# A change to a kernel

A Trainium2 kernel in raw Bass. Each change is traced through the code before it is run; then its result is given, and at the end why.

## The inputs

The reference program's inputs, by name, type and shape:

~~~text
x: float32 [4, 512, 256]
ctx_1024: float32 [4, 512, 256]
g_xattn: float32 [2]
g_ffn: float32 [2]
L0_ffn_gate_w: float32 [32, 256]
L0_ffn_expert_gate: float32 [32, 128, 256]
L0_ffn_expert_up: float32 [32, 128, 256]
L0_ffn_expert_down: float32 [32, 256, 128]
L0_ffn_shared_gate_w: float32 [128, 256]
L0_ffn_shared_up_w: float32 [128, 256]
L0_ffn_shared_down_w: float32 [256, 128]
L1_xattn_w_sim: float32 [768]
L1_xattn_b_sim: float32 [1]
L1_xattn_W_qv: float32 [1024, 256]
L1_xattn_b_qv: float32 [256]
L1_ffn_gate_w: float32 [8, 256]
L1_ffn_gate_bias: float32 [8]
L1_ffn_w1: float32 [8, 256, 256]
L1_ffn_w3: float32 [8, 256, 256]
L1_ffn_w2: float32 [8, 256, 256]
L1_ffn_sw1: float32 [512, 256]
L1_ffn_sw3: float32 [512, 256]
L1_ffn_sw2: float32 [256, 512]
~~~

## The kernel

This version passes the check below. Parts that the changes do not touch are left out, as marked.

~~~python
from contextlib import ExitStack
import concourse.bass as bass
from concourse import mybir
P = 128
BATCH, SEQ, DIM = 4, 512, 256
TOKENS = BATCH * SEQ
TILES = TOKENS // P
TPB = SEQ // P
CH = DIM // P
HEADS, HD = 16, 16
PAIRS = HEADS // 2
BAND = 64
WIN = P + 2 * BAND
# ... lines 14 to 20 left out
EPS = 1e-5
FF = 128
UNITS = TILES * PAIRS
WCOLS = 2 * CH * FF + DIM
E0, TOP0, GROUPS0, TOPG0 = 32, 8, 8, 4
E1, TOP1 = 8, 2
SH0, SH1 = 1, 4
SLOTS = P
BLOCKS = ((TOKENS * TOP0 - E0) // SLOTS + E0, (TOKENS * TOP1 - E1) // SLOTS + E1)
# ... lines 30 to 32 left out
XG_RING, Y_RING, W_RING = 8, 3, 4
FIRST, PFIRST = (0, BLOCKS[0]), (0, PAIRED[0])
ALU = mybir.AluOpType
ACT = mybir.ActivationFunctionType
AX_X = mybir.AxisListType.X
# ... lines 38 to 41 left out
U32 = mybir.dt.uint32
I32 = mybir.dt.int32
RMAX = bass.bass_isa.ReduceOp.max
RADD = bass.bass_isa.ReduceOp.add
# ... lines 46 to 49 left out
def gated_xattn_moe_kernel(nc, x_in, kt_in, v_in, ctx_in, ctxt_in, consts_in, gates_in, rw0_in, w0_in,
                           wsim_in, w1row_in, bsim_in, wqv_in, bqv_in, rw1_in, rbias1_in, w1_in, out):
    ctx = ExitStack()
    with ctx:
        def sb(name, shape, dt, scope=ctx):
            return scope.enter_context(nc.sbuf_tensor(name, shape, dt))
        def sem(name):
            return ctx.enter_context(nc.semaphore(name))
        bank = [ctx.enter_context(nc.psum_tensor(f"bank{i}", [P, 512], F32)) for i in range(8)]
        x = sb("x", [P, TILES, DIM], F32)
        consts = sb("consts", [P, P + 2 + TPB * WIN], F32)
        ident = consts[:, 0:P]
# ... lines 62 to 64 left out
        tg = sb("tg", [P, 4], F32)
        stats = sb("stats", [P, TILES, 6], F32)
        meanvar = sb("meanvar", [P, TILES, 2], F32)
# ... lines 68 to 73 stand in the diff
        kst = sb("kst", [P, PAIRS, KCOLS], F32R, a0)
        kraw = sb("kraw", [P, 2, 896], F32, a0)
        khl0 = sb("khl0", [P, 2, 2, P + WIN], F32R, a0)
# ... lines 77 to 93 left out
        xn = sb("xn", [P, TILES, DIM], F32)
# ... lines 95 to 102 left out
        before = sb("before", [P, P], BF16)
        ones = sb("ones", [P, P], BF16)
        slot_of = sb("slot_of", [P, TILES, 8], U32)
# ... lines 106 to 165 left out
        a1 = ExitStack()
        yg0 = sb("yg0", [P, Y_TILES, TOP0, DIM], F32, a1)
        craw = sb("craw", [P, 2, CH, SEQ], F32, a1)
        traw = sb("traw", [P, 2, TPB, DIM], F32, a1)
        enc = sb("enc", [P, CH, SEQ], F32, a1)
        aenc = sb("aenc", [P, CH, SEQ], F32, a1)
        prob1 = sb("prob1", [P, TPB, SEQ], F32, a1)
        p1t = sb("p1t", [P, TPB, SEQ], F32, a1)
        hq = sb("hq", [P, CH, SEQ], F32, a1)
        prod = sb("prod", [P, CH, SEQ], F32, a1)
        wqv = sb("wqv", [P, 4 * CH, DIM], F32, a1)
        w14 = sb("w14", [P, CH, DIM], F32, a1)
# ... lines 178 to 184 stand in the diff
        nm1 = sb("nm1", [P, TPB], F32, a1)
        den1 = sb("den1", [P, TPB], F32, a1)
# ... lines 187 to 199 stand in the diff
        s_bandf = sem("band_loaded")
        s_gates = sem("gates_loaded")
        s_x = [sem(f"x_loaded{b}") for b in range(BATCH)]
        s_kraw = sem("kraw_loaded")
        s_vraw = [sem(f"vraw_loaded{i}") for i in range(2)]
        s_tg = sem("tanh_ready")
# ... lines 206 to 212 stand in the diff
        s_kst0 = s_yst = [sem(f"stored{g}_") for g in range(4)]
        s_kst = {i: sem(f"k_stacked{i}") for i in (1, 2)}
        s_va = sem("v_parts_act")
# ... lines 216 to 232 left out
        LEFT = {
# ... lines 234 to 236 left out
            "xn": 4,
# ... lines 238 to 269 left out
        class Moe:
            def __init__(self, n):
                self.n = {k: n * v for k, v in LEFT.items()}
                self.rs = sem(f"route_step{n}")
                self.wload = [sem(f"w_loaded_{i}_{n}") for i in range(2)]
# ... lines 275 to 277 left out
                self.xn = own["xn"]
# ... lines 279 to 305 left out
                self.brow = own["brow"]
                self.exp = own["exp"]
                self.rows = own["rows"]
# ... lines 309 to 315 stand in the diff
        s_xtl = sem("slots_copied")
        s_sye = sem("s_y_scaled")
        s_sw = sem("expert_loaded")
        s_xg = [sem(f"gathered_{i}_") for i in range(XG_RING)]
        s_yg = [sem(f"y_gathered_{i}_") for i in range(Y_TILES)]
# ... lines 321 to 339 left out
        def q_transpose(pe, t, h, par, to):
            pe.wait_ge(s_ql, t + 1)
            for j in range(4):
                src = f32(qn[:, par, 4 * h + j].rearrange("p a b -> p (a b)"))
                mm = pe.transpose(to[:, j * P:(j + 1) * P], src, ident)
            mm.then_inc(s_tq, 1)
        def attention_tensor(pe):
# ... lines 347 to 349 left out
            def step(t, k, par, last):
                u = 8 * t + k
                if not last:
# ... lines 353 to 366 left out
                    for hh in range(2):
                        ks = kst[:, k, 128 * t:128 * t + WIN] if isinstance(t, int) else kst[:, k, bass.ds(128 * t, WIN)]
                        mm = pe.matmul(sp[:, hh * WIN:(hh + 1) * WIN], qm[:, par, hh, k, :], ks,
                                       start=False, stop=True, skip_group_check=True)
                    mm.then_inc(s_s, 1)
# ... lines 372 to 374 left out
                if late(u, 3) and not (isinstance(u, int) and u - 3 >= UNITS):
# ... lines 376 to 378 left out
                    for hh in range(2):
                        for kb in range(2):
                            mm = pe.transpose(bank[2 + (k + 1) % 2][:, hh * WIN + kb * P:hh * WIN + kb * P + P],
                                              prob[:, (k + 1) % 4, hh, kb * P:(kb + 1) * P], ident)
                    mm.then_inc(s_pt, 1)
                if late(u, 5):
# ... lines 385 to 393 left out
                    for hh in range(2):
# ... lines 395 to 397 left out
                        for kb in range(2):
# ... lines 399 to 402 left out
                            for part in (pth, ptl):
                                mm = pe.matmul(o, part[:, (k + 3) % 4, hh, kb * P:(kb + 1) * P], vv,
                                               start=(n == 0), stop=(n == 3))
                                n += 1
                    mm.then_inc(s_pv, 1)
# ... lines 408 to 574 left out
        def attention_pool(pool):
# ... lines 576 to 581 left out
            def q_mask(t, par, h):
# ... lines 583 to 586 left out
                for hh in range(2):
                    m = head_mask[:, hh:hh + 1].unsqueeze(2).broadcast_to([P, 4, P])
                    nc.gpsimd.tensor_tensor(qm[:, par, hh, pairs], f32(qst[:, pairs, :]), m, ALU.mult).then_inc(s_qm, 1)
            def x_update(t, h):
                n = 2 * t + h
                pool.wait_ge(s_o, 2 * n + 2)
                nc.gpsimd.tensor_tensor(rdeng[:, h, :], rden[:, h, :], tg[:, 0:1].broadcast_to([P, PAIRS]),
                                        ALU.mult).then_inc(s_rr, 1)
                pool.wait_ge(s_rr, n + 1)
                nc.gpsimd.tensor_tensor(osum[:, h], osum[:, h],
                                        rdeng[:, h, :].unsqueeze(2).broadcast_to([P, PAIRS, HD]),
                                        ALU.mult).then_inc(s_os, 1)
# ... lines 599 to 603 left out
                nc.gpsimd.tensor_tensor(xt, xt, osum[:, h].rearrange("p a b -> p (a b)"), ALU.add).then_inc(s_xa, 1)
# ... lines 605 to 622 left out
            nc.gpsimd.tensor_copy(identb[:, :], ident).then_inc(s_identb, 1)
# ... lines 624 to 628 left out
            for b in range(1, BATCH):
# ... lines 630 to 640 left out
            ln_rsqrt(pool, 1, 0)
            ln_rsqrt(pool, 1, 1)
            x_update(TILES - 1, 1)
            ln_rsqrt(pool, 1, 2)
        def ln_stats(dve, n, b):
# ... lines 646 to 649 left out
            op.then_inc(s_ln[n], 1)
            dve.wait_ge(s_ln[n], 2 * b + 1)
            for t in range(TPB * b, TPB * b + TPB):
                op = nc.vector.bn_aggr(meanvar[:, t, :], stats[:, t, :])
            op.then_inc(s_ln[n], 1)
        def ln_rsqrt(pool, n, b):
            ts = slice(TPB * b, TPB * b + TPB)
            pool.wait_ge(s_ln[n], 2 * b + 2)
# ... lines 658 to 665 stand in the diff
            op.then_inc(ready, 1)
        X_BANKS = ((0, 2), (1, 3), (6, 7), (6, 7))
        def x_transposes(pe, m, b):
            pe.wait_ge(m.xn, m.n["xn"] + b + 1)
            if b == 3:
                pe.wait_ge(m.xl, m.n["xl"] + 2 * b)
            for c in range(CH):
                for j in range(TPB):
                    mm = pe.transpose(bank[X_BANKS[b][c]][:, j * P:(j + 1) * P],
                                      xn[:, TPB * b + j, c * P:(c + 1) * P], ident)
                mm.then_inc(m.tr, 1)
# ... lines 677 to 681 left out
        def x_low(dve, m, b):
            for c in range(CH):
                dve.wait_ge(m.xh, m.n["xh"] + 2 * b + c + 1)
                cols = slice(b * SEQ, (b + 1) * SEQ)
                nc.vector.tensor_tensor(xl[:, c, cols], bank[X_BANKS[b][c]][:, :], f32(xh[:, c, cols]),
                                        ALU.subtract).then_inc(m.xl, 1)
        def moe_tensor(pe, L, m, nb):
# ... lines 689 to 691 left out
            def logits(b):
# ... lines 693 to 698 left out
                for c in range(CH):
                    for wp in range(2):
                        for xp in (xh, xl):
                            mm = pe.matmul(bank[4][0:ne, :], rwhl[:, c, wp * ne:(wp + 1) * ne],
                                           xp[:, c, b * SEQ:(b + 1) * SEQ], start=(n == 0), stop=(n == 7))
                            n += 1
                mm.then_inc(m.lt, 1)
            def logits_by_token(b):
                pe.wait_ge(m.ltc, m.n["ltc"] + b + 1)
                for j in range(TPB):
                    t = TPB * b + j
                    mm = pe.transpose(bank[5][:, t * ne:(t + 1) * ne], lgt[0:ne, b % 2, j * P:(j + 1) * P],
                                      ident[0:ne, 0:ne])
                mm.then_inc(m.lg, 1)
            def gate_up(v, b, par):
# ... lines 714 to 718 left out
                for half, ready in ((0, m.gate), (1, m.up)):
# ... lines 720 to 723 left out
                    for c in range(CH):
                        w = slice((CH * half + c) * FF, (CH * half + c + 1) * FF)
                        for wp, xp in ((wh, xh), (wh, xl), (wl, xh)):
                            mm = pe.matmul(o[:, :], wp[:, par, w], xp[:, c, b * SEQ:(b + 1) * SEQ],
                                           start=(n == 0), stop=(n == 5))
                            n += 1
                    mm.then_inc(ready, 1)
            def down(v, b, par):
                vp = b % 2
                if v == 1:
                    pe.wait_ge(m.xl, m.n["xl"] + 2 * BATCH)
# ... lines 735 to 737 left out
                for j in range(TPB):
                    o = bank[6 + j // 2][:, (j % 2) * DIM:(j % 2 + 1) * DIM]
                    n = 0
                    for hp, wp in ((hidh, wh), (hidh, wl), (hidl, wh)):
                        mm = pe.matmul(o, hp[:, vp, j * P:(j + 1) * P], wp[:, par, 2 * CH * FF:WCOLS],
                                       start=(n == 0), stop=(n == 2))
                        n += 1
                mm.then_inc(m.y, 1)
            def ranks():
# ... lines 747 to 755 left out
                for t in range(TILES):
                    mm = pe.matmul(bank[5][:, 0:ne], ones[:, :], mask[:, t, 0:ne], start=(t == 0),
                                   stop=(t == TILES - 1))
                mm.then_inc(m.rank, 1)
            def table(tiles):
                for t in tiles:
                    pe.wait_ge(m.hots, m.n["hots"] + t + 1)
                    for j in range(top):
                        mm = pe.matmul(bank[5][:, P:P + cols], hot_tok[:, t % 2, :, j], hot_hi[:, t % 2, 0:cols, j],
# ... lines 765 to 814 left out
        def sparse_tensor(pe, L, m):
            first, blocks, halves = FIRST[L], BLOCKS[L], 1 + L
            slot = {}
            def slots_transposed(i):
# ... lines 819 to 821 left out
                for c in range(CH):
                    mm = pe.transpose(bank[i % 2][:, c * P:(c + 1) * P], xg[:, (first + i) % XG_RING, c * P:(c + 1) * P],
                                      ident)
                mm.then_inc(s_xt, 1)
            def gate_up(k):
# ... lines 827 to 830 left out
                for c in range(CH):
                    w = sw[:, bass.ds(slot[i] + u, 1), 0:2 * CH * FF].rearrange("p a (h c f) -> p (a h) c f", h=2, c=CH)
                    mm = pe.matmul(bank[2 + k % 2][:, 0:2 * FF], xgt[:, i % 3, c * P:(c + 1) * P], w[:, :, c, :],
# ... lines 834 to 869 left out
        def moe_scalar(act, L, m, nb, route):
# ... lines 871 to 927 left out
            for v in range(4, 4 * nb):
# ... lines 929 to 931 left out
                if v % 4 == 2 and v // 4 + 1 < nb:
                    weights_hi(v // 4 + 1, (v // 4 + 1) % 2, 16 * ((v // 4 + 1) // 2 + 1))
        def sparse_scalar(act, L, m):
            first, blocks, halves = FIRST[L], BLOCKS[L], 1 + L
            def silu(k):
                act.wait_ge(s_sgate, UNITS + first + k + 1)
                if k >= 2:
                    act.wait_ge(s_sh, UNITS + first + k - 1)
                nc.scalar.activation(ssil[:, k % 2, :], bank[2 + k % 2][:, 0:FF], ACT.Silu).then_inc(s_ssil, 1)
            def y_scaled(i, e):
                q = PFIRST[L] + i // 2
                act.wait_ge(s_sy, UNITS + first + halves * (i + 1))
                if i % 2 == 0 and q >= Y_RING:
                    act.wait_ge(s_yst[q % Y_RING], 64 + 16 * (q // Y_RING))
                nc.scalar.activation(ysb[:, q % Y_RING, i % 2, :], bank[6 + i % 2][:, 0:DIM], ACT.Copy,
                                     scale=xg[:, (first + i) % XG_RING, bass.ds(DIM + e, 1)]).then_inc(s_sye, 1)
            def store(q):
                n = min(2, blocks - 2 * q)
                act.wait_ge(s_sye, first + 2 * q + n)
# ... lines 951 to 954 left out
            for k in range(blocks * halves + 2):
# ... lines 956 to 961 left out
                if scaled:
                    if i % 2 == 0 and i:
                        store(i // 2 - 1)
# ... lines 965 to 971 stand in the diff
            def add(v):
                b = v % 4
                dve.wait_ge(m.y, m.n["y"] + v + 1)
                if v >= 4:
                    dve.wait_ge(m.acc, m.n["acc"] + v - 3)
                for j in range(TPB):
                    t = TPB * b + j
                    op = nc.vector.scalar_tensor_tensor(
                        out=x[:, t, :], in0=bank[6 + j // 2][:, (j % 2) * DIM:(j % 2 + 1) * DIM],
                        scalar=tg[:, 2 + L:3 + L], in1=x[:, t, :], op0=ALU.mult, op1=ALU.add)
                op.then_inc(m.acc, 1)
            def hidden(v):
# ... lines 984 to 988 left out
                nc.vector.tensor_tensor(hid[:, vp], sil[:, vp], bank[2 + vp][:, :], ALU.mult).then_inc(m.h, 1)
# ... lines 990 to 993 left out
            if L == 0:
                ln_norm(dve, n, 0, m.xn)
                ln_norm(dve, n, 1, m.xn)
# ... lines 997 to 999 left out
                                    ALU.subtract).then_inc(m.rlo, 1)
            if L == 0:
                ln_norm(dve, n, 2, m.xn)
# ... lines 1003 to 1008 stand in the diff
            hidden(1)
            x_low(dve, m, 3)
            hidden(2)
            first()
            if L == 0:
                for part in routing:
                    part()
                hidden(3)
                add(0)
                ranked()
                weights()
                add(1)
                hots(range(0, 4))
                add(2)
                hots(range(4, 8))
                add(3)
                hots(range(8, TILES))
                indices()
            else:
                add(0)
                add(1)
                parts = {4: routing[0:1], 5: routing[1:2], 6: routing[2:3], 8: (ranked,), 9: (weights,)}
                for v in range(3, 4 * nb):
# ... lines 1032 to 1036 left out
                    add(v - 1)
# ... lines 1038 to 1044 left out
        def sparse_vector(dve, L, m):
            first, blocks, halves = FIRST[L], BLOCKS[L], 1 + L
            def slots_copied(i):
                if L == 0:
                    dve.wait_ge(s_sw, dve.value_load(needed[0:1, i:i + 1], min_val=16, max_val=16 * E0))
                dve.wait_ge(s_xt, 2 * TILES + first + i + 1)
                if i >= 3:
                    dve.wait_ge(s_sgate, UNITS + first + halves * (i - 2))
                nc.vector.tensor_copy(xgt[:, i % 3, :], bank[i % 2][:, 0:CH * P]).then_inc(s_xtl, 1)
            def hidden(k):
                dve.wait_ge(s_ssil, UNITS + first + k + 1)
                if k >= 2:
                    dve.wait_ge(s_ht, UNITS + first + k - 1)
                nc.vector.tensor_tensor(shid[:, k % 2, :], ssil[:, k % 2, :], bank[2 + k % 2][:, FF:2 * FF],
                                        ALU.mult).then_inc(s_sh, 1)
            def hidden_copied(k):
                dve.wait_ge(s_ht, UNITS + first + k + 1)
                if k >= 2:
                    dve.wait_ge(s_sy, UNITS + first + k - 1)
# ... lines 1064 to 1075 left out
        def moe_pool(pool, L, m, nb):
# ... lines 1077 to 1079 left out
            def tables():
# ... lines 1081 to 1090 left out
                               allow_small_or_imprecise_dtypes=True).then_inc(s_tabs, 1)
                nc.gpsimd.memset(ones[:, :], 1.0)
                pool.wait_ge(s_tabs, 1)
# ... lines 1094 to 1100 stand in the diff
                low(1, 1)
            for v in range(min(8, 4 * nb)):
                if v == 7:
# ... lines 1104 to 1106 left out
            if nb > 3:
                low(3, 1)
        def sparse_pool(pool, L, m):
            pool.wait_ge(m.rows, m.n["rows"] + 16 * (BATCH + 1))
            pool.wait_ge(m.idx, m.n["idx"] + 1)
            first = FIRST[L]
            for i in range(BLOCKS[L]):
                if i >= XG_RING:
                    pool.wait_ge(s_sye, first + i - XG_RING + 1)
                nc.gpsimd.indirect_dma_start(
                    xg[:, (first + i) % XG_RING, 0:ROW[L]], None, rows[L],
                    bass.IndirectOffsetOnAxis(gather_idx[:, i:i + 1], 0)).then_inc(s_xg[(first + i) % XG_RING], 16)
        def y_slots_stored(pool, L, m):
            for r in range(Y_RING):
                pool.wait_ge(s_yst[r], 64 + 16 * len(range(r, PFIRST[L] + PAIRED[L], Y_RING)))
            pool.wait_ge(m.acc, m.n["acc"] + 4 * (SH0, SH1)[L])
        def y_gathered(pool, L, t, first=0, last=TOP0):
            yg = (yg0, yg1)[L]
            if t >= Y_TILES and first == 0:
                pool.wait_ge(s_ysum, TILES * L + t - Y_TILES + 1)
            for j in range(first, min(last, (TOP0, TOP1)[L])):
                nc.gpsimd.indirect_dma_start(
                    yg[:, t % Y_TILES, j, :], None, ybuf[L],
                    bass.IndirectOffsetOnAxis(slot_of[:, t, j:j + 1], 0)).then_inc(s_yg[t % Y_TILES], 16)
        def y_pair_added(dve, L, t):
            top, yg = (TOP0, TOP1)[L], (yg0, yg1)[L]
            n = top
            while n > 2:
                n //= 2
                for tt in (t, t + 1):
# ... lines 1137 to 1141 left out
                    nc.vector.tensor_tensor(yg[:, q, 0:n, :], yg[:, q, 0:n, :], yg[:, q, n:2 * n, :],
                                            ALU.add).then_inc(s_ytree, 1)
            for tt in (t, t + 1):
# ... lines 1145 to 1151 left out
                nc.vector.tensor_tensor(ysum[:, tt % 2, :], yg[:, q, 0, :], yg[:, q, 1, :], ALU.add).then_inc(s_ysum, 1)
            for tt in (t, t + 1):
                dve.wait_ge(s_ysum, TILES * L + tt + 1)
                nc.vector.tensor_tensor(x[:, tt, :], x[:, tt, :], ysum[:, tt % 2, :], ALU.add).then_inc(s_yadd, 1)
# ... lines 1156 to 1158 left out
        def moe_sync(sp, L, m, nb, w_in):
# ... lines 1160 to 1167 left out
            for b in range(BATCH):
                ts = slice(TPB * b, TPB * b + TPB)
                sp.wait_ge(m.xn, m.n["xn"] + b + 1)
                sp.dma_start(by_token[:, ts, 0:DIM], xn[:, ts, :]).then_inc(m.rows, 16)
# ... lines 1172 to 1178 left out
        def expert_load(sp, L, w_in, v):
            if v:
                sp.wait_ge(s_sw, 16 * (E0 * L + v))
            sp.dma_start(sw[:, v % W_RING], w_in[(SH0, SH1)[L] + v]).then_inc(s_sw, 16)
# ... lines 1183 to 1189 left out
        class Chain:
            def __init__(self, eng, s):
                self.eng, self.s, self.n = eng, s, 0
            def __call__(self, op):
                op.then_inc(self.s, 1)
                self.n += 1
                self.eng.wait_ge(self.s, self.n)
# ... lines 1197 to 1271 left out
        def route0_vector(dve, m):
            link = Chain(dve, m.rs)
            sg = sc[:, :, :].rearrange("p t (g k) -> p t g k", g=GROUPS0)
            def first():
                take_logits(dve, m, E0)
            def groups():
                dve.wait_ge(m.ra, m.n["ra"] + 1)
                link(nc.vector.tensor_reduce(gs[:, :, :], sg, AX_X, ALU.add))
            def candidates():
                link(nc.vector.tensor_tensor(msc[:, :, :].rearrange("p t (g k) -> p t g k", g=GROUPS0), sg,
                                             cmp[:, :, :].unsqueeze(3).broadcast_to([P, TILES, GROUPS0, E0 // GROUPS0]),
                                             ALU.mult))
                for t in range(TILES):
                    op = nc.vector.max(top8[:, t, :], msc[:, t, :])
                link(op)
            def chosen():
                for t in range(TILES):
                    op = nc.vector.match_replace(out=rep[:, t, :], in_to_replace=top8[:, t, :], in_values=msc[:, t, :],
                                                 imm_value=-1.0)
                link(op)
                link(nc.vector.tensor_tensor(selw[:, :, :], rep[:, :, :], msc[:, :, :], ALU.not_equal))
                nc.vector.tensor_copy(mask[:, :, :], selw[:, :, :]).then_inc(m.mask, 1)
            def ranked():
                ranks_to_slots(dve, m, link, 0, selw[:, :, :])
            def weights():
                link(nc.vector.tensor_tensor(selw[:, :, :], selw[:, :, :], msc[:, :, :], ALU.mult))
                link(nc.vector.tensor_reduce(rsum[:, :], selw[:, :, :], AX_X, ALU.add))
                link(nc.vector.tensor_scalar(rsum[:, :], rsum[:, :], 1e-12, None, ALU.max))
                link(nc.vector.reciprocal(rrec[:, :], rsum[:, :]))
                link(nc.vector.tensor_scalar(rrec[:, :], rrec[:, :], tg[:, 2:3], None, ALU.mult))
                nc.vector.tensor_tensor(cw[:, :, :], selw[:, :, :], over_experts(rrec[:, :], E0), ALU.mult).then_inc(m.cw, 1)
            def hots(tiles):
                one_hots(dve, m, 0, tiles)
            def indices():
                gather_lists(dve, m, link, 0)
            return first, (groups, *mark_largest(link, TOPG0), candidates, chosen), (ranked, weights, hots, indices)
# ... lines 1308 to 1310 left out
        def route1_vector(dve, m):
            link = Chain(dve, m.rs)
            def first():
                take_logits(dve, m, E1)
                link(nc.vector.tensor_reduce(rmx[:, :], lg[:, :, 0:E1], AX_X, ALU.max))
                link(nc.vector.tensor_tensor(msc[:, :, 0:E1], lg[:, :, 0:E1], over_experts(rmx[:, :], E1), ALU.subtract))
            def softmax():
                dve.wait_ge(m.ra, m.n["ra"] + 1)
                link(nc.vector.tensor_reduce(rsum[:, :], rep[:, :, 0:E1], AX_X, ALU.add))
                link(nc.vector.reciprocal(rrec[:, :], rsum[:, :]))
                link(nc.vector.tensor_tensor(sc[:, :, 0:E1], rep[:, :, 0:E1], over_experts(rrec[:, :], E1), ALU.mult))
                link(nc.vector.tensor_tensor(gs[:, :, :], sc[:, :, 0:E1],
                                             rbias[:, :].unsqueeze(1).broadcast_to([P, TILES, E1]), ALU.add))
            sort, mark = mark_largest(link, TOP1)
            def marked():
                mark()
                nc.vector.tensor_copy(mask[:, :, 0:E1], cmp[:, :, :]).then_inc(m.mask, 1)
            def ranked():
                ranks_to_slots(dve, m, link, 1, cmp[:, :, :])
            def weights():
                link(nc.vector.tensor_tensor(selw[:, :, 0:E1], cmp[:, :, :], sc[:, :, 0:E1], ALU.mult))
                nc.vector.tensor_scalar(cw[:, :, 0:E1], selw[:, :, 0:E1], tg[:, 3:4], None, ALU.mult).then_inc(m.cw, 1)
            def hots(tiles):
                one_hots(dve, m, 1, tiles)
            def indices():
                gather_lists(dve, m, link, 1)
            return first, (softmax, sort, marked), (ranked, weights, hots, indices)
# ... lines 1338 to 1340 left out
        def sync_a1(sp):
            sp.wait_ge(s_sye, BLOCKS[0])
            for b in range(BATCH):
# ... lines 1344 to 1346 left out
                if b >= 2:
                    sp.wait_ge(A["hq"], 2 * (b - 1))
                sp.dma_start(traw[:, b % 2], ctx_in[:, b * TPB:(b + 1) * TPB, :]).then_inc(A[f"ctx{b % 2}"], 16)
                if b == 0:
                    sp.dma_start(rraw[:, :, 0:E1], rw1_in).then_inc(moe[1].rload, 16)
                    sp.dma_start(rbias[:, :], rbias1_in.broadcast_to([P, E1])).then_inc(moe[1].rload, 16)
        def parameters_a1(sp):
# ... lines 1354 to 1356 left out
            sp.dma_start(bqv1[:, :], bqv_in).then_inc(A["par"], 16)
            sp.dma_start(wqv[:, :, :], wqv_in).then_inc(A["wq"], 16)
        def tensor_a1(pe):
            def transposes(b):
                pe.wait_ge(A["xn"], b + 1)
                for c in range(CH):
                    for j in range(TPB):
                        mm = pe.transpose(bank[2 + c][:, j * P:(j + 1) * P], xn[:, TPB * b + j, c * P:(c + 1) * P],
                                          ident)
                    mm.then_inc(A["tr"], 1)
            def scores(b):
                pe.wait_ge(A[f"ctx_t{b % 2}"], 16 * (b // 2 + 1))
                pe.wait_ge(A["a"], 2 * b + 2)
                for j in range(TPB):
                    if 4 * b + j >= 2:
                        pe.wait_ge(A["p"], 4 * b + j - 1)
                    for c in range(CH):
                        mm = pe.matmul(bank[j % 2][:, :], aenc[:, c, j * P:(j + 1) * P], craw[:, b % 2, c, :],
                                       start=(c == 0), stop=(c == CH - 1))
                    mm.then_inc(A["sim"], 1)
            def probs_transposed(b):
# ... lines 1378 to 1380 left out
                for jc in range(TPB):
                    if jc >= 2:
                        pe.wait_ge(A["pth"], 4 * b + jc - 1)
                    for j in range(TPB):
# ... lines 1385 to 1393 stand in the diff
                        mm = pe.matmul(bank[6 + c][:, :], traw[:, b % 2, jc, c * P:(c + 1) * P], p1t[:, jc, :],
# ... lines 1395 to 1405 stand in the diff
                for j0 in (0, 2):
                    for g, f in ((1, hq), (2, prod), (0, enc)):
                        if j0 == 0:
                            if g == 0:
                                pe.wait_ge(A["w14"], b + 1)
                            else:
                                pe.wait_ge(A["hqh" if g == 1 else "prod"], 2 * b + 2)
# ... lines 1413 to 1419 stand in the diff
                            if g == 0:
                                mm.then_inc(A["o"], 1)
            pe.wait_ge(A["par"], 64)
            pe.wait_ge(A["wq"], 16)
            pe.wait_ge(A["one"], 1)
            for b in range(BATCH):
# ... lines 1426 to 1431 stand in the diff
                    pe.wait_ge(A["hbc"], BATCH)
                    x_transposes(pe, moe[1], 0)
                    x_transposes(pe, moe[1], 1)
                output(b)
        def scalar_a1(act):
            def encoder(b):
                for c in range(CH):
                    act.wait_ge(A["tr"], 2 * b + c + 1)
                    nc.scalar.activation(enc[:, c, :], bank[2 + c][:, :], ACT.Copy).then_inc(A["enc"], 1)
# ... lines 1441 to 1445 left out
            def row_exp(b):
                act.wait_ge(A["ngmx"], b + 1)
                nc.scalar.activation(eb[:, :], msim[:, :], ACT.Exp, bias=ngmx1[:, :],
                                     accum_out=ebs[:, :]).then_inc(A["eb"], 1)
# ... lines 1450 to 1453 left out
            def attended_copied(b):
                for c in range(CH):
                    act.wait_ge(A["hq"], 2 * b + c + 1)
                    nc.scalar.activation(hq[:, c, :], bank[6 + c][:, :], ACT.Copy).then_inc(A["hqh"], 1)
            for b in range(BATCH):
                encoder(b)
                softmax(b)
                probs_copied(b)
                row_exp(b)
                attended_copied(b)
# ... lines 1464 to 1470 stand in the diff
                for j in range(TPB):
                    if 4 * b + j:
                        dve.wait_ge(A["r"], 4 * b + j)
                    nc.vector.tensor_tensor_reduce(out=junk[:, :], in0=xn[:, TPB * b + j, :], in1=w1row[:, :], scale=1.0,
                                                   scalar=bsim[:, 0:1], op0=ALU.mult, op1=ALU.add,
                                                   accum_out=rterm[:, j:j + 1]).then_inc(A["r"], 1)
            def encoder(b):
                for c in range(CH):
                    dve.wait_ge(A["enc"], 2 * b + c + 1)
                    nc.vector.tensor_scalar(aenc[:, c, :], bank[2 + c][:, :], wsim[:, 1, c:c + 1], wsim[:, 0, c:c + 1],
                                            ALU.mult, ALU.add).then_inc(A["a"], 1)
            def maximum(b, j):
                dve.wait_ge(A["sim"], 4 * b + j + 1)
                nc.vector.tensor_reduce(nm1[:, j:j + 1], bank[j % 2][:, :], AX_X, ALU.max,
                                        negate=True).then_inc(A["nm"], 1)
            def normalised(b, j):
                dve.wait_ge(A["p"], 4 * b + j + 1)
                nc.vector.reciprocal(rd1[:, j:j + 1], den1[:, j:j + 1]).then_inc(A["rd"], 1)
                dve.wait_ge(A["rd"], 4 * b + j + 1)
                nc.vector.tensor_scalar(prob1[:, j, :], prob1[:, j, :], rd1[:, j:j + 1], None,
                                        ALU.mult).then_inc(A["pn"], 1)
            def row_maxima(b):
                dve.wait_ge(A["nm"], 4 * b + 4)
                dve.wait_ge(A["r"], 4 * b + 4)
                if b:
                    dve.wait_ge(A["eb"], b)
# ... lines 1497 to 1510 stand in the diff
                    nc.vector.tensor_tensor(prod[:, c, :], enc[:, c, :], bank[6 + c][:, :],
# ... lines 1512 to 1518 stand in the diff
                                                        in1=wqv[:, c, :], op0=ALU.mult, op1=ALU.add)
                op.then_inc(A["w14"], 1)
            def residual(b):
                for j in (0, 2, 1, 3):
# ... lines 1523 to 1525 left out
                    nc.vector.scalar_tensor_tensor(out=x[:, t, :], in0=bank[4 + j % 2][:, (j // 2) * DIM:(j // 2 + 1) * DIM], scalar=tg[:, 1:2],
                                                   in1=x[:, t, :], op0=ALU.mult, op1=ALU.add).then_inc(A["x"], 1)
            y_pair_added(dve, 0, 0)
# ... lines 1529 to 1536 stand in the diff
                    residual(b - 1)
                dve.wait_ge(A["xn"], b + 1)
                row_terms(b)
# ... lines 1540 to 1544 left out
                maximum(b, 3)
                row_maxima(b)
                normalised(b, 2)
                normalised(b, 3)
# ... lines 1549 to 1554 stand in the diff
                products(b)
                row_softmax(b)
                weights_by_bar(b)
                if b:
                    ln_norm(dve, 3, b - 1, moe[1].xn)
# ... lines 1560 to 1597 stand in the diff
                if s >= 1:
                    sp.wait_ge(s_klo, s)
                a, b = KPIECES[s]
                sp.dma_start(kraw[:, :, 0:b - a], kt_in[:, :, a:b]).then_inc(s_kraw, 16)
# ... lines 1602 to 1633 left out
            for L, (nb, w_in) in enumerate(((SH0, w0_in), (SH1, w1_in))):
# ... lines 1635 to 1641 left out
                moe_sync(sp, L, m, nb, w_in)
# ... lines 1643 to 1647 left out
            for b in range(BATCH):
                sp.wait_ge(s_yadd, TILES + TPB * (b + 1))
                sp.dma_start(out[:, b * TPB:(b + 1) * TPB, :], x[:, b * TPB:(b + 1) * TPB, :]).then_inc(s_out, 16)
            sp.wait_ge(s_out, 16 * BATCH)
        @block.tensor
        def _(pe):
            attention_tensor(pe)
            moe_tensor(pe, 0, moe[0], SH0)
            sparse_tensor(pe, 0, moe[0])
            tensor_a1(pe)
            moe_tensor(pe, 1, moe[1], SH1)
            sparse_tensor(pe, 1, moe[1])
        @block.scalar
        def _(act):
            attention_scalar(act)
            moe_scalar(act, 0, moe[0], SH0, route0_scalar)
            sparse_scalar(act, 0, moe[0])
            for r in range(Y_RING):
                act.wait_ge(s_yst[r], 64 + 16 * len(range(r, PFIRST[0] + PAIRED[0], Y_RING)))
            scalar_a1(act)
            moe_scalar(act, 1, moe[1], SH1, route1_scalar)
            sparse_scalar(act, 1, moe[1])
# ... lines 1670 to 1681 stand in the diff
        @block.gpsimd
        def _(pool):
            attention_pool(pool)
            moe_pool(pool, 0, moe[0], SH0)
            sparse_pool(pool, 0, moe[0])
            y_slots_stored(pool, 0, moe[0])
            pool_a1(pool)
            moe_pool(pool, 1, moe[1], SH1)
            sparse_pool(pool, 1, moe[1])
            y_slots_stored(pool, 1, moe[1])
            for t in range(TILES):
                y_gathered(pool, 1, t)
# ... lines 1694 to 1738 left out
~~~

## The check

Each version is built for the chip and then run in the instruction-level simulator with its race detector on. The run must end, and the outputs must be finite and agree with the reference within bounds. A version can fail by a data race, a semaphore race, a deadlock, NaN or inf, wrong values, a read of memory that it has not written, or a refusal by the build. The simulator fills memory that was never written with NaN and refuses most reads of bytes that still belong to an earlier tile.

## Change 1, to the kernel above

~~~diff
--- before.py
+++ after.py
@@ -68,6 +68,9 @@
         varp = sb("varp", [P, TILES], F32)
         minus_half = sb("minus_half", [P, TPB], F32)
         rstd = sb("rstd", [P, TILES], F32)
+        root_half = sb("root_half", [P, TPB], F32)
+        root_step = sb("root_step", [P, TPB], F32)
+        root_bits = sb("root_bits", [P, TPB], U32)
         rows = [nc.dram_tensor(f"token_rows{L}", (TOKENS, ROW[L]), F32).ap() for L in range(2)]
         ybuf = [nc.dram_tensor(f"slot_rows{L}", (BLOCKS[L] * SLOTS, DIM), F32).ap() for L in range(2)]
         a0 = ExitStack()
@@ -178,7 +181,7 @@
         wsim = sb("wsim", [P, 2, CH], F32, a1)
         w1row = sb("w1row", [P, DIM], F32, a1)
         bqv1 = sb("bqv1", [1, DIM], F32, a1)
-        ones1 = sb("ones1", [1, P], F32, a1)
+        ones1 = sb("ones1", [P, P], F32, a1)
         bsim = sb("bsim", [P, 1], F32, a1)
         junk = sb("junk", [P, DIM], F32, a1)
         rterm = sb("rterm", [P, TPB], F32, a1)
@@ -187,13 +190,11 @@
         rd1 = sb("rd1", [P, TPB], F32, a1)
         msim = sb("msim", [P, TPB], F32, a1)
         mx1 = sb("mx1", [P, 1], F32, a1)
-        gmx1 = sb("gmx1", [P, 1], F32, a1)
+        nmx1 = sb("nmx1", [1, 1], F32, a1)
         ngmx1 = sb("ngmx1", [P, 1], F32, a1)
         eb = sb("eb", [P, TPB], F32, a1)
         ebs = sb("ebs", [P, 1], F32, a1)
-        ebt = sb("ebt", [P, 1], F32, a1)
         ebr = sb("ebr", [P, 1], F32, a1)
-        batt = sb("batt", [P, TPB], F32, a1)
         hbar = sb("hbar", [P, CH], F32, a1)
         a1.close()
         s_const = sem("const_loaded")
@@ -206,7 +207,8 @@
         s_band = sem("band_ready")
         s_identb = sem("identb_ready")
         s_ln = [sem(f"ln_stats{i}") for i in range(4)]
-        s_lnp = [sem(f"ln_rsqrt{i}") for i in range(4)]
+        s_lnp = [sem(f"ln_rsqrt{i}") for i in range(2)]
+        s_root = sem("ln_root_step")
         s_fill = sem("pool_filled")
         s_khi = sem("k_hi")
         s_klo = sem("k_lo")
@@ -309,7 +311,7 @@
         moe = [Moe(0), Moe(1)]
         A = {n: sem("a1_" + n) for n in (
             "par", "wq", "ctx_t0", "ctx_t1", "ctx0", "ctx1", "xn", "tr", "enc", "a", "r", "sim", "nm", "p", "rd", "pn", "pt", "pth",
-            "msim", "mx", "gmx", "ngmx", "eb", "ebt", "ebr", "batt", "hb", "hbc", "w14", "hq", "hqh", "prod", "o", "x",
+            "msim", "mx", "mxt", "nmx", "gmx", "ngmx", "eb", "ebt", "ebr", "hb", "hbc", "w14", "hq", "hqh", "prod", "o", "x",
             "one")}
         s_out = sem("out_stored")
         s_tabs = sem("tables_filled")
@@ -658,8 +660,20 @@
             nc.gpsimd.tensor_scalar(varp[:, ts], meanvar[:, ts, 1], EPS, None, ALU.add).then_inc(s_lnp[n], 1)
             pool.wait_ge(s_lnp[n], 2 * b + 1)
             nc.gpsimd.tensor_tensor(rstd[:, ts], varp[:, ts], minus_half[:, :], ALU.pow).then_inc(s_lnp[n], 1)
+        def ln_root(link, b):
+            ts = slice(TPB * b, TPB * b + TPB)
+            r = rstd[:, ts]
+            link(nc.vector.tensor_scalar(varp[:, ts], meanvar[:, ts, 1], EPS, None, ALU.add))
+            nc.vector.tensor_scalar(root_half[:, :], varp[:, ts], -0.5, None, ALU.mult)
+            link(nc.vector.tensor_scalar(root_bits[:, :], varp[:, ts].bitcast(U32), 1, None, ALU.logical_shift_right))
+            link(nc.vector.tensor_scalar(r.bitcast(U32), root_bits[:, :], -1.0, float(0x5F3759DF), ALU.mult, ALU.add))
+            for _ in range(3):
+                link(nc.vector.tensor_tensor(root_step[:, :], root_half[:, :], r, ALU.mult))
+                link(nc.vector.tensor_tensor(root_step[:, :], root_step[:, :], r, ALU.mult))
+                link(nc.vector.scalar_tensor_tensor(out=r, in0=root_step[:, :], scalar=1.5, in1=r, op0=ALU.add, op1=ALU.mult))
         def ln_norm(dve, n, b, ready):
-            dve.wait_ge(s_lnp[n], 2 * b + 2)
+            if n < 2:
+                dve.wait_ge(s_lnp[n], 2 * b + 2)
             for t in range(TPB * b, TPB * b + TPB):
                 op = nc.vector.tensor_scalar(xn[:, t, :], x[:, t, :], meanvar[:, t, 0:1], rstd[:, t:t + 1],
                                              ALU.subtract, ALU.mult)
@@ -965,7 +979,7 @@
                     y_scaled(i, e)
             for q in range((blocks - 1) // 2, PAIRED[L]):
                 store(q)
-        def moe_vector(dve, L, m, nb, first, routing, tables):
+        def moe_vector(dve, L, m, nb, root, first, routing, tables):
             n = 1 + 2 * L
             ne = (E0, E1)[L]
             ranked, weights, hots, indices = tables
@@ -1003,6 +1017,9 @@
                 x_low(dve, m, 1)
                 dve.wait_ge(s_xa, 2 * TILES)
             ln_stats(dve, n, 3)
+            if L == 1:
+                dve.wait_ge(s_ln[n], 2 * BATCH)
+                ln_root(root, 3)
             x_low(dve, m, 2)
             ln_norm(dve, n, 3, m.xn)
             hidden(0)
@@ -1094,7 +1111,8 @@
                 nc.gpsimd.tensor_scalar(before[:, :], iota_lo[:, :, 0], part_id[:, 0:1], None,
                                         ALU.is_gt).then_inc(s_tabs, 1)
             low(0, 0)
-            ln_rsqrt(pool, 1 + 2 * L, 3)
+            if L == 0:
+                ln_rsqrt(pool, 1, 3)
             if L == 0:
                 tables()
             if nb > 1:
@@ -1385,9 +1403,18 @@
                         mm = pe.transpose(bank[4 + jc % 2][:, j * P:(j + 1) * P], prob1[:, j, jc * P:(jc + 1) * P],
                                           ident)
                     mm.then_inc(A["pt"], 1)
+            def maxima_transposed(b):
+                pe.wait_ge(A["mx"], b + 1)
+                pe.transpose(bank[2][0:1, P:2 * P], mx1[:, 0:1], ident).then_inc(A["mxt"], 1)
+            def maximum_spread(b):
+                pe.wait_ge(A["nmx"], b + 1)
+                pe.matmul(bank[2][:, CH + 1:CH + 2], ones1[0:1, :], nmx1[0:1, 0:1], start=True,
+                          stop=True).then_inc(A["gmx"], 1)
             def attended(b):
                 pe.wait_ge(A[f"ctx{b % 2}"], 16 * (b // 2 + 1))
                 for c in range(CH):
+                    if c:
+                        maximum_spread(b)
                     for jc in range(TPB):
                         if c == 0:
                             pe.wait_ge(A["pth"], 4 * b + jc + 1)
@@ -1395,11 +1422,11 @@
                                        start=(jc == 0), stop=(jc == TPB - 1))
                     mm.then_inc(A["hq"], 1)
             def context_bar(b):
-                pe.wait_ge(A["batt"], b + 1)
-                pe.wait_ge(A["enc"], 2 * b + 2)
+                pe.wait_ge(A["eb"], b + 1)
+                pe.matmul(bank[2][:, CH:CH + 1], ones1[:, :], ebs[:, 0:1], start=True, stop=True).then_inc(A["ebt"], 1)
                 for c in range(CH):
                     for j in range(TPB):
-                        mm = pe.matmul(bank[2][:, c:c + 1], xn[:, TPB * b + j, c * P:(c + 1) * P], batt[:, j:j + 1],
+                        mm = pe.matmul(bank[2][:, c:c + 1], xn[:, TPB * b + j, c * P:(c + 1) * P], eb[:, j:j + 1],
                                        start=(j == 0), stop=(j == TPB - 1))
                 mm.then_inc(A["hb"], 1)
             def output(b):
@@ -1413,7 +1440,7 @@
                         for j in (j0, j0 + 1):
                             o = bank[4 + j % 2][:, (j // 2) * DIM:(j // 2 + 1) * DIM]
                             if g == 1:
-                                pe.matmul(o, ones1[:, :], bqv1[:, :], start=True, stop=False)
+                                pe.matmul(o, ones1[0:1, :], bqv1[:, :], start=True, stop=False)
                             for c in range(CH):
                                 w = w14[:, c, :] if g == 0 else wqv[:, CH * g + c, :]
                                 mm = pe.matmul(o, f[:, c, j * P:(j + 1) * P], w, start=False, stop=(g == 0 and c == CH - 1))
@@ -1426,6 +1453,7 @@
                 transposes(b)
                 scores(b)
                 probs_transposed(b)
+                maxima_transposed(b)
                 attended(b)
                 context_bar(b)
                 if b == BATCH - 1:
@@ -1464,7 +1492,7 @@
                 if b == BATCH - 1:
                     x_high(act, moe[1], 0)
                     x_high(act, moe[1], 1)
-        def vector_a1(dve):
+        def vector_a1(dve, root):
             def row_terms(b):
                 if b:
                     dve.wait_ge(A["msim"], b)
@@ -1497,14 +1525,15 @@
                 nc.vector.tensor_tensor(msim[:, :], rterm[:, :], nm1[:, :], ALU.subtract).then_inc(A["msim"], 1)
                 dve.wait_ge(A["msim"], b + 1)
                 nc.vector.tensor_reduce(mx1[:, :], msim[:, :], AX_X, ALU.max).then_inc(A["mx"], 1)
+            def largest(b):
+                dve.wait_ge(A["mxt"], b + 1)
+                nc.vector.tensor_reduce(nmx1[:, :], bank[2][0:1, P:2 * P], AX_X, ALU.max, negate=True).then_inc(A["nmx"], 1)
             def negated_maximum(b):
                 dve.wait_ge(A["gmx"], b + 1)
-                nc.vector.tensor_scalar(ngmx1[:, :], gmx1[:, :], -1.0, None, ALU.mult).then_inc(A["ngmx"], 1)
+                nc.vector.tensor_copy(ngmx1[:, :], bank[2][:, CH + 1:CH + 2]).then_inc(A["ngmx"], 1)
             def row_softmax(b):
                 dve.wait_ge(A["ebt"], b + 1)
-                nc.vector.reciprocal(ebr[:, :], ebt[:, :]).then_inc(A["ebr"], 1)
-                dve.wait_ge(A["ebr"], b + 1)
-                nc.vector.tensor_scalar(batt[:, :], eb[:, :], ebr[:, 0:1], None, ALU.mult).then_inc(A["batt"], 1)
+                nc.vector.reciprocal(ebr[:, :], bank[2][:, CH:CH + 1]).then_inc(A["ebr"], 1)
             def products(b):
                 for c in range(CH):
                     dve.wait_ge(A["hqh"], 2 * b + c + 1)
@@ -1512,7 +1541,8 @@
                                             ALU.mult).then_inc(A["prod"], 1)
             def weights_by_bar(b):
                 dve.wait_ge(A["hb"], b + 1)
-                nc.vector.tensor_copy(hbar[:, :], bank[2][:, 0:CH]).then_inc(A["hbc"], 1)
+                dve.wait_ge(A["ebr"], b + 1)
+                nc.vector.tensor_scalar(hbar[:, :], bank[2][:, 0:CH], ebr[:, 0:1], None, ALU.mult).then_inc(A["hbc"], 1)
                 dve.wait_ge(A["hbc"], b + 1)
                 for c in range(CH):
                     op = nc.vector.scalar_tensor_tensor(out=w14[:, c, :], in0=wqv[:, 3 * CH + c, :], scalar=hbar[:, c:c + 1],
@@ -1529,8 +1559,10 @@
             y_pair_added(dve, 0, 2)
             stats_of_summed(dve, 0)
             nc.vector.memset(ones1[:, :], 1.0).then_inc(A["one"], 1)
+            dve.wait_ge(s_ln[2], 2)
+            ln_root(root, 0)
+            ln_norm(dve, 2, 0, A["xn"])
             dve.wait_ge(A["par"], 64)
-            ln_norm(dve, 2, 0, A["xn"])
             for b in range(BATCH):
                 encoder(b)
                 if b:
@@ -1549,6 +1581,10 @@
                 if b:
                     dve.wait_ge(A["x"], 4 * b)
                     ln_stats(dve, 3, b - 1)
+                largest(b)
+                if b:
+                    dve.wait_ge(s_ln[3], 2 * b)
+                    ln_root(root, b - 1)
                 negated_maximum(b)
                 if b + 1 < BATCH:
                     y_pair_added(dve, 0, 4 * b + 4)
@@ -1560,38 +1596,16 @@
                 if b + 1 < BATCH:
                     y_pair_added(dve, 0, 4 * b + 6)
                     stats_of_summed(dve, b + 1)
+                    dve.wait_ge(s_ln[2], 2 * b + 4)
+                    ln_root(root, b + 1)
                     ln_norm(dve, 2, b + 1, A["xn"])
                 else:
                     x_low(dve, moe[1], 0)
                     x_low(dve, moe[1], 1)
             residual(BATCH - 1)
         def pool_a1(pool):
-            def row_max(b):
-                pool.wait_ge(A["mx"], b + 1)
-                nc.gpsimd.partition_all_reduce(gmx1[:, :], mx1[:, :], P, RMAX).then_inc(A["gmx"], 1)
-            def row_sum(b):
-                pool.wait_ge(A["eb"], b + 1)
-                nc.gpsimd.partition_all_reduce(ebt[:, :], ebs[:, :], P, RADD).then_inc(A["ebt"], 1)
-            for t in range(TPB):
+            for t in range(TILES):
                 y_gathered(pool, 0, t)
-            y_gathered(pool, 0, TPB, 0, 6)
-            for b in range(BATCH):
-                t = TPB * (b + 1)
-                ln_rsqrt(pool, 2, b)
-                if b + 1 < BATCH:
-                    y_gathered(pool, 0, t, 6, 8)
-                    y_gathered(pool, 0, t + 1)
-                row_max(b)
-                if b + 1 < BATCH:
-                    y_gathered(pool, 0, t + 2, 0, 6)
-                if b:
-                    ln_rsqrt(pool, 3, b - 1)
-                row_sum(b)
-                if b + 1 < BATCH:
-                    y_gathered(pool, 0, t + 2, 6, 8)
-                    y_gathered(pool, 0, t + 3)
-                if b + 2 < BATCH:
-                    y_gathered(pool, 0, t + 4, 0, 6)
         @block.sync
         def _(sp):
             def load_keys(s):
@@ -1670,12 +1684,13 @@
         @block.vector
         def _(dve):
             attention_vector(dve)
-            moe_vector(dve, 0, moe[0], SH0, *route0_vector(dve, moe[0]))
+            root = Chain(dve, s_root)
+            moe_vector(dve, 0, moe[0], SH0, root, *route0_vector(dve, moe[0]))
             sparse_vector(dve, 0, moe[0])
             dve.wait_ge(moe[0].rows, moe[0].n["rows"] + 16 * (BATCH + 1))
-            vector_a1(dve)
+            vector_a1(dve, root)
             dve.wait_ge(A["x"], TILES)
-            moe_vector(dve, 1, moe[1], SH1, *route1_vector(dve, moe[1]))
+            moe_vector(dve, 1, moe[1], SH1, root, *route1_vector(dve, moe[1]))
             sparse_vector(dve, 1, moe[1])
             for t in range(0, TILES, 2):
                 y_pair_added(dve, 1, t)
~~~

### Trace

1. Hunks in order.
- New SBUF `root_half`, `root_step`, `root_bits` [P,4].
- `ones1` grows to [P,P]; `gmx1`, `ebt`, `batt` go; `nmx1` [1,1] comes.
- `s_lnp` shrinks to 2; `s_root` is added; `A` gains "mxt", "nmx", loses "batt" (net +1).
- `ln_root`: rsqrt on VectorE, seed plus three Newton steps; `ln_norm` waits on `s_lnp` only for n < 2.
- `moe_vector` runs `ln_root(root, 3)` for L == 1; `moe_pool` keeps `ln_rsqrt` for L == 0.
- TensorE: `maxima_transposed` writes `bank[2][0:1, 128:256]`, `maximum_spread` writes column 3, `context_bar` writes columns 2, 0, 1.
- VectorE: `largest`, `negated_maximum`, `row_softmax`, `weights_by_bar` read bank 2; `ln_root` calls are inserted.
- `pool_a1` keeps only the gathers.

2. Names and space. Semaphores: minus two, plus one, plus one, so the count is unchanged. `s_lnp[n]` is indexed only with n < 2 in the printed calls. `RMAX`, `RADD` become unused. `ones1` rows stay 512 bytes. `ones1` is fully written by `memset(ones1[:, :], 1.0)` and TensorE waits `A["one"] >= 1` before its loop.

3. `ln_root` ordering. The unlinked write of `root_half` reads `varp` after the first link. Its first reader is `tensor_tensor(root_step, root_half, r)`, which comes after two linked VectorE instructions issued behind the write. The Trainium skill, "VectorE: DVE Perf Modes", says a semaphore or one intervening DVE instruction removes a same-engine stale read; both are present. The next call's overwrite of `root_half` follows the previous call's last link. `meanvar` reads: first call waits `s_ln[2] >= 2`; loop calls wait `2b+4` (b=0: 4, batch 1's aggregate; b=2: 8) and `s_ln[3] >= 2b` (b=1: 2; b=3: 6); the MoE call waits 8. Each equals the `bn_aggr` increment of that batch. `ln_norm` follows the last link on `r`.

4. Is `rstd` slice b−1 overwritten too early by layer 3? `ln_root(root, b-1)` at trip b overwrites `rstd` of batch b−1; layer 2's `ln_norm` of that batch completed before `dve.wait_ge(A["xn"], b)` in trip b−1. Layer 2's `ln_root(b+1)` uses another slice. Those waits order it.

5. `ln_root` values. The shift by 1 on a U32 view halves the bit pattern, about 5.3e8 for variance near 1. The second op computes −bits + 1.597e9 in fp32 and writes U32; spacing near 1e9 is 64 units, a relative error near 1e-5 on a seed already 3.4% off. Newton: `root_step = −0.5·v·r·r`, then `(root_step + 1.5)·r`. Error 3.4e-2 → 1.7e-3 → 4.5e-6 → rounding level. Whether the builder accepts an integer immediate shift and a U32 output of an fp32 multiply is not settled by the printed lines.

6. Maximum path, values. The transpose of `mx1` [128,1] gives [1,128] on partition 0; the negated max goes to `nmx1`; `ones1[0:1,:]` (K=1, M=128) times `nmx1` spreads −max to 128 partitions, as the Exp bias needs. Column 2 is the sum of `ebs` over partitions; `hbar` is (xnᵀ·eb)/sum, equal to the old xnᵀ·batt. Groups in bank 2 run one after another, each opening with `start=True`; a later start clears bits, not data, so columns 2 and 3 survive.

7. Bank 2 against the encoder readers. `maxima_transposed(b)` waits `A["mx"] >= b+1`, produced on VectorE after its `encoder(b)`; `scores(b)` already waited `A["a"] >= 2b+2`, each of which follows `A["enc"]`. That also covers the removed `pe.wait_ge(A["enc"], 2 * b + 2)`. `largest` waits "mxt"; `maximum_spread` waits "nmx", so the read of columns 128:256 is over; `negated_maximum` waits "gmx"; `context_bar` waits "eb", which follows "ngmx". This chain is closed link by link.

8. Bank 2 inside `context_bar`. The first matmul writes column 2 and carries `.then_inc(A["ebt"], 1)`. TensorE then issues eight matmuls into `bank[2][:, c:c + 1]`, all 128 partitions, with no wait between. VectorE's `row_softmax` does `dve.wait_ge(A["ebt"], b + 1)` and then `reciprocal(ebr, bank[2][:, CH:CH + 1])`. Does anything order that read against the eight writes? For b=0: `row_softmax` waits "ebt" ≥ 1; the preceding `products(0)` waits "hqh" ≥ 1, 2, which derive from "hq" increments issued before `context_bar`. `y_pair_added` waits on gathers. The wait `A["hb"] >= b+1` sits in `weights_by_bar`, after the reciprocal. TensorE waits on nothing from VectorE between. So a VectorE read of column 2 and TensorE writes of columns 0 and 1 of the same bank and quadrants are unordered. The Trainium skill, "PSUM — Partial Sum Buffer", states that two engines on one bank × quadrant collide even at disjoint columns, and that guarding is by bank, not address. The old `row_softmax` read SBUF `ebt`, so this access is new. On the chip VectorE is probably still in `products` while the short matmuls finish, so real overlap is unlikely; the missing order holds on every trip from b=0. The bytes themselves do not overlap, so the finding rests on the check counting bank conflicts.

9. Next use of bank 2. `transposes(b+1)` waits `A["xn"] >= b+2`, from `ln_norm` after `weights_by_bar(b)`; for b=3, `x_transposes` into bank 2 waits `A["hbc"] >= 4`. `hbc` follows "ebr". These readers are finished in time.

10. Removed pool waits. `eb` and `ebs` overwritten by `row_exp(b+1)` after "ngmx" b+2, which follows "gmx" from a matmul issued after `context_bar(b)`; matmuls complete in order. `mx1` is rewritten after `largest(b)` saw "mxt". `nmx1` is rewritten after "gmx" was seen. `ebr` is rewritten after `hbc` was waited. `xn` is not rewritten for batch b until trip b+1.

11. Deadlock. TensorE in `attended` c=0 needs "pth", from ScalarE's `probs_copied`, before `row_exp`. At c=1 it needs "nmx": VectorE's `largest` needs "mxt", issued earlier, and `A["x"] >= 4b` from its own `residual(b-1)`. `row_exp` needs "ngmx", from "gmx", issued before "hq" c=1. `products` needs `attended_copied`, after `row_exp`. GpSimd's gathers wait `s_ysum` of tile t − Y_TILES, produced in tile order by VectorE, and nothing else now waits on GpSimd. No cycle forms.

12. Weighing. Counts, values and lifetimes close. One access stays open: the reciprocal's read of `bank[2]` column 2 beside the eight `hbar` matmuls in that bank, unordered from batch 0. A builder refusal in `ln_root` would come earlier but is not shown by any line. The forecast is a PSUM bank conflict, with a pass possible if only overlapping bytes are tracked.

Verdict before the run: it fails with a data race (chance of passing: 36 in 100).

### Result

The version failed with a data race.

~~~text
PsumBankConflict: PSUM bank conflict (core 0): DVE READ(bank2) and the earlier PE WRITE(bank2) both use PSUM bank 2, partitions 0-31, and nothing orders them: the earlier instruction is PE instruction #3390 and engine DVE is only synchronized with PE instructions through #3382.
Prior Instruction I-9844 :  PE Matmult out=[dt.float32@bank2_set+1:[[512, 128], [1, 1]]] in=[dt.float32@eb_set+3:[[4, 128], [1, 1]], dt.float32@xn_set+896:[[4096, 128], [1, 128]]] start_tensor_calc=False stop_tensor_calc=True tile_size=(128, 128) tile_position=(0, 0)  update:S[a1_hb]++1
Current Instruction I-23471 : DVE Reciprocal wait:S[a1_ebt]>=1 out=[dt.float32@ebr_set:[[1, 128], [1, 1]]] in=[dt.float32@bank2_set+2:[[512, 128], [1, 1]]]  update:S[a1_ebr]++1
~~~

## Trying a fix

Step 8 found this fault. DVE I-23471 read bank 2 column 2 after `a1_ebt` reached 1, synchronized through PE #3382; PE #3390, the last of eight later matmuls, carries `a1_hb`. `row_softmax` must wait for `A["hb"]` before its bank read.

~~~diff
--- before.py
+++ after.py
@@ -1534,4 +1534,5 @@
             def row_softmax(b):
                 dve.wait_ge(A["ebt"], b + 1)
+                dve.wait_ge(A["hb"], b + 1)
                 nc.vector.reciprocal(ebr[:, :], bank[2][:, CH:CH + 1]).then_inc(A["ebr"], 1)
             def products(b):
~~~

The added wait puts the reciprocal after all eight context matmuls, and the next write of bank 2 already waits for VectorE's later work. No cycle forms: `context_bar` needs only "eb", whose exponential precedes this wait. No space or semaphore is added. The remaining risk is a hidden fault: `pool_a1` lost its waits for `A["mx"]`, `A["eb"]` and `s_ln`, so left-out parts of `moe_pool` may start too early, and the values of `ln_root` have not yet been compared. A pass is more likely. Chance of passing: 76 in 100.

The patched version passed the check.

The pass confirms that with the added wait no conflict or race is reported, and that the outputs, which use `ln_root`'s results, stay within bounds; it was not run on a chip. The patch cures the fault and gives up only the overlap of the reciprocal with the eight matmuls. The kept `A["ebt"]` wait is now redundant. Issuing the column 2 matmul, with its increment, behind the eight others would also close the order; no run tested that.

## Why change 1 failed

The deciding rule is the one that step 8 takes from the PSUM page: two engines on one bank × quadrant collide even at disjoint columns. Before the change, the reciprocal read SBUF `ebt`, and `weights_by_bar` read columns 0 and 1 behind `A["hb"]`.

A chip would be harmed whenever the accesses overlap: that page gives a collision error and wrong read data. How often they overlap was not measured.

The trace in hindsight. Step 8 decided the case, and steps 7 and 9 hold beside it.

The runs settle two doubts. The check counts bank conflicts at disjoint columns (steps 8, 12). The builder accepts the shift and U32 output in `ln_root`, and the patched version keeps them, with outputs within bounds in the simulator (step 5).

Step 8's "real overlap is unlikely" was a guess, not run. Step 2's "become unused", step 3's `s_ln[2]` counts, step 8's waits of `y_pair_added` and step 11's source of "pth" rested on left-out lines. So did the forecast's worry about `moe_pool`; the patched version's run reported no fault there.

To carry over. When a change packs several results into one PSUM bank and signals one of them early, check that another engine's read is ordered against every TensorE write to that bank in the same quadrants, not only against the write of its own column: the read waits for the later writes, or the later writes wait for the read.
